# A change to a kernel

A Trainium2 kernel in Tile. Each change is traced through the code before it is run; then its result is given, and at the end why.

## The inputs

From the reference program:

~~~python
kernel_name = 'mk_macaron_d2_jaxref_r8_5c5668'
~~~

The reference program's inputs, by name, type and shape:

~~~text
L0_attn_x: float32 [4, 512, 128]
L0_attn_W_q: float32 [1024, 128]
L0_attn_W_k: float32 [1024, 128]
L0_attn_W_v: float32 [1024, 128]
L0_attn_W_o: float32 [128, 1024]
L0_ffn_Wg: float32 [128, 8]
L0_ffn_bg: float32 [8]
L0_ffn_W1: float32 [8, 128, 512]
L0_ffn_b1: float32 [8, 512]
L0_ffn_W2: float32 [8, 512, 128]
L0_ffn_b2: float32 [8, 128]
L1_attn_W_Q: float32 [128, 128]
L1_attn_W_K: float32 [128, 128]
L1_attn_W_V: float32 [128, 128]
L1_attn_W_K_prime: float32 [128, 128]
L1_attn_W_O: float32 [128, 128]
L1_attn_alpha: float32 []
L1_ffn_Wqkv: float32 [6, 128, 3072]
L1_ffn_q_scale: float32 [6, 64]
L1_ffn_k_scale: float32 [6, 64]
L1_ffn_Wo: float32 [6, 1024, 128]
L1_ffn_ln_g: float32 [6, 128]
L1_ffn_ln_b: float32 [6, 128]
L1_ffn_W1: float32 [6, 128, 682]
L1_ffn_b1: float32 [6, 682]
L1_ffn_W2: float32 [6, 341, 128]
L1_ffn_b2: float32 [6, 128]
~~~

## The kernel

This version passes the check below.

~~~python
import math
from functools import partial
from contextlib import ExitStack, contextmanager
import numpy as np
import concourse.bass as bass
import concourse.tile as tile
from concourse import mybir
F32 = mybir.dt.float32
FR = mybir.dt.float32r
BF16 = mybir.dt.bfloat16
AF = mybir.ActivationFunctionType
ALU = mybir.AluOpType
AX = mybir.AxisListType
NB, T, D = 4, 512, 128
DEPTH, HEADS, DH, WIN = 6, 16, 64, 32
NPAIR = HEADS // 2
NBLK = T // 128
E0, H0 = 8, 512
NEG = -1.0e30
LA = 3
def f32(ap):
    return ap.bitcast(F32)
class Net:
    def __init__(self, ctx, tc, t):
        self.tc, self.nc, self.t = tc, tc.nc, t
        en = ctx.enter_context
        self.cp = en(tc.tile_pool(name="cp", bufs=1))
        self.sb = self.ps = None
        self.dr = en(tc.tile_pool(name="dr", bufs=3, space=bass.MemoryType.DRAM))
        self.n = 0
        self.wd, self.saved = [], {}
        self.consts()
    @contextmanager
    def phase(self, name, px, lnset=True):
        self.px, self.lnset = px, lnset
        with self.tc.tile_pool(name=f"sb{name}", bufs=2) as sb, self.tc.tile_pool(
            name=f"ps{name}", bufs=1, space=bass.MemoryType.PSUM
        ) as ps:
            self.sb, self.ps = sb, ps
            yield
    def uid(self, s):
        self.n += 1
        return f"{s}{self.n}"
    def S(self, tag, shape, dt=F32, bufs=None):
        return self.sb.tile(shape, dt, tag=tag, name=self.uid(tag), bufs=bufs)
    def P(self, tag, bufs, shape=(128, 512)):
        return self.ps.tile(list(shape), F32, tag=tag, name=self.uid(tag), bufs=bufs)
    def PX(self, shape=(128, 512)):
        return self.P(*self.px, shape)
    def C(self, name, shape, dt=F32):
        return self.cp.tile(shape, dt, tag=name, name=name)
    def consts(self):
        nc, t = self.nc, self.t
        self.ident = self.C("ident", [128, 128])
        nc.sync.dma_start(self.ident, t["c_ident"])
        self.identb = self.C("identb", [128, 128], BF16)
        nc.vector.tensor_copy(self.identb, self.ident)
        cen = self.C("cen0", [128, 128])
        nc.sync.dma_start(cen, t["c_center"])
        self.cen = self.C("cen", [128, 128], FR)
        nc.vector.tensor_copy(self.cen, cen)
        self.ones = self.C("ones", [128, 128])
        nc.vector.memset(self.ones, 1.0 / 128.0)
        self.eps = self.C("eps", [128, 1])
        nc.vector.memset(self.eps, 1e-5)
        self.lnb = self.C("lnb", [128, 1])
        nc.vector.memset(self.lnb, 15.0 * math.log(2.0))
        self.mask = self.C("mask", [128, 2, 64], BF16)
        m32 = self.C("mask32", [128, 2, 64])
        nc.sync.dma_start(m32, t["c_mask"])
        nc.vector.tensor_copy(self.mask, m32)
        self.rope = self.C("rope", [128, NBLK, 8, 32])
        nc.sync.dma_start(self.rope, t["c_rope"])
        self.X = [self.C(f"x{b}", [128, T + 1]) for b in range(NB)]
        for b in range(NB):
            nc.vector.memset(self.X[b][:, 0:1], 0.0)
    def mm3(self, out, lh, ll, rh, rl, start=True, stop=True):
        mm = self.nc.tensor.matmul
        mm(out, lhsT=lh, rhs=rh, start=start, stop=False)
        mm(out, lhsT=lh, rhs=rl, start=False, stop=False)
        mm(out, lhsT=ll, rhs=rh, start=False, stop=stop)
    def split_shifted(self, b, tag, bufs=None):
        nc, x = self.nc, self.X[b]
        hi = self.S(tag + "h", [128, T], FR, bufs)
        lo = self.S(tag + "l", [128, T], FR, bufs)
        for r, o in ((slice(0, 64), 1), (slice(64, 128), 0)):
            nc.vector.tensor_copy(hi[r], x[r, o : o + T])
            nc.gpsimd.tensor_tensor(lo[r], x[r, o : o + T], f32(hi[r]), ALU.subtract)
        return hi, lo
    def split_plain(self, b, tag):
        nc, x = self.nc, self.X[b]
        hi = self.S(tag + "h", [128, T], FR, 1)
        lo = self.S(tag + "l", [128, T], FR, 1)
        nc.vector.tensor_copy(hi, x[:, 1 : T + 1])
        nc.gpsimd.tensor_tensor(lo, x[:, 1 : T + 1], f32(hi), ALU.subtract)
        return hi, lo
    def norm_from_split(self, hi, lo, g=None, bias=None, tag="xn"):
        nc = self.nc
        xc = self.PX()
        nc.tensor.matmul(xc, lhsT=self.cen, rhs=hi, start=True, stop=False)
        nc.tensor.matmul(xc, lhsT=self.cen, rhs=lo, start=False, stop=True)
        sq = self.S("ft", [128, T], bufs=3)
        qi = nc.scalar.activation(sq, xc, AF.Square)
        if self.lnset:
            with self.tc.issue_after(qi.ins):
                nc.scalar.preload_act_table_set("natural_log_exp_and_others")
        vp = self.PX()
        nc.tensor.matmul(vp, lhsT=self.ones, rhs=sq, start=True, stop=True)
        lnv = self.S("ft", [128, T], bufs=3)
        nc.scalar.activation(lnv, vp, AF.Ln, bias=self.eps)
        nc.scalar.activation(lnv, lnv, AF.Exp, scale=-0.5)
        xn = self.S("ft", [128, T], bufs=3)
        nc.vector.tensor_tensor(xn, xc, lnv, ALU.mult)
        if g is not None:
            nc.vector.tensor_scalar(xn, xn, g, bias, ALU.mult, ALU.add)
        return xn
    def split(self, src, tag, bufs=None):
        nc = self.nc
        hi = self.S(tag + "h", [128, T], FR, bufs)
        lo = self.S(tag + "l", [128, T], FR, bufs)
        nc.vector.tensor_copy(hi, src)
        nc.gpsimd.tensor_tensor(lo, src, f32(hi), ALU.subtract)
        return hi, lo
    def lt_prepare(self, l):
        nc, t = self.nc, self.t
        self.wd.append([self.dr.tile([128, 2, 512], F32, tag=f"wd{l}_{c}", name=f"wd{l}_{c}", bufs=1) for c in range(8)]
                       + [self.dr.tile([128, 2, 1152], F32, tag=f"wf{l}", name=f"wf{l}", bufs=1)])
        def plain(src, dst, n):
            raw = self.S("wraw", [128, 512])
            nc.sync.dma_start(raw[:, 0:n], src)
            wt = self.S("wprep", [128, 2, 512], FR)
            nc.scalar.copy(wt[:, 0, 0:n], raw[:, 0:n])
            nc.gpsimd.tensor_tensor(wt[:, 1, 0:n], raw[:, 0:n], f32(wt[:, 0, 0:n]), ALU.subtract)
            nc.sync.dma_start(dst, f32(wt[:, :, 0:n]))
        def fused(half):
            vo = self.S("wvo", [128, 4, 2, 128], bufs=1)
            nc.sync.dma_start(vo, t["wvo"][l, :, 4 * half : 4 * half + 4])
            for e in range(2):
                p = self.PX()
                r = slice(64 * e, 64 * e + 64)
                for j in range(4):
                    nc.tensor.matmul(p[:, 128 * j : 128 * j + 128], lhsT=vo[r, j, 0, :], rhs=vo[r, j, 1, :], start=True, stop=True)
                wt = self.S("wprep", [128, 2, 512], FR)
                nc.scalar.copy(wt[:, 0, :], p)
                nc.vector.tensor_tensor(wt[:, 1, :], p, f32(wt[:, 0, :]), ALU.subtract)
                nc.sync.dma_start(self.wd[l][4 + 2 * half + e], f32(wt))
        tasks = [partial(plain, t["wqk"][l, :, c * 512 : (c + 1) * 512], self.wd[l][c], 512) for c in range(4)]
        tasks += [partial(fused, half) for half in range(2)]
        tasks += [partial(plain, t["wffn"][l, :, 384 * c : 384 * c + 384], self.wd[l][8][:, :, 384 * c : 384 * c + 384], 384) for c in range(3)]
        return tasks
    def load512(self, l, c):
        wt = self.S("w512", [128, 2, 512], FR, bufs=10)
        self.nc.sync.dma_start(f32(wt), self.wd[l][c])
        return wt
    def lt_small(self, w, l):
        nc, t = self.nc, self.t
        col = self.S("wcol", [128, 9])
        nc.sync.dma_start(col, t["wcol"][l])
        w["col"] = col
        sc = self.S("wsc", [128, 8, 32], bufs=1)
        nc.sync.dma_start(sc, t["wsc"][l : l + 1].to_broadcast([128, 8, 32]))
        w["sc"] = sc
    def lt_table(self, w):
        tab = self.S("wtab", [128, NBLK, 8, 32], bufs=1)
        self.nc.gpsimd.tensor_tensor(tab, self.rope, w["sc"].unsqueeze(1).to_broadcast([128, NBLK, 8, 32]), ALU.mult)
        w["tab"] = tab
    def lt_ffn_weights(self, w, l):
        wf = self.S("wf", [128, 2, 1152], FR, bufs=1)
        self.nc.sync.dma_start(f32(wf), self.wd[l][8])
        w["ffn"] = wf
    def proj(self, w, b, i, hl):
        nc = self.nc
        hi, lo = hl
        cs = slice(128 * i, 128 * i + 128)
        hat = []
        ss = self.S("ss", [128, 2, 16])
        for z in range(2):
            h = self.S(f"hat{z}", [128, 16, 64], bufs=3)
            r = self.S("rot", [128, 16, 64], bufs=2)
            sq = self.S("sq", [128, 2, 16, 32], bufs=2)
            for half in range(2):
                p = self.PX()
                wt = w["qk"][2 * z + half]
                self.mm3(p, hi[:, cs], lo[:, cs], wt[:, 0, :], wt[:, 1, :])
                p3 = p.rearrange("p (h i) -> p h i", h=16)
                nc.scalar.activation(sq[:, half], p3, AF.Square)
                own = slice(32 * half, 32 * half + 32)
                oth = slice(32 - 32 * half, 64 - 32 * half)
                tb = lambda kk: w["tab"][:, i, 4 * z + kk : 4 * z + kk + 1, :].to_broadcast([128, 16, 32])
                nc.vector.tensor_tensor(h[:, :, own], p3, tb(2 * half), ALU.mult)
                nc.vector.tensor_tensor(r[:, :, oth], p3, tb(2 * half + 1), ALU.mult)
            nc.vector.tensor_reduce(ss[:, z, :], sq.rearrange("p a h i -> p h a i"), AX.XY, ALU.add)
            nc.gpsimd.tensor_tensor(h, h, r, ALU.add)
            hat.append(h)
        ssc = self.S("ssc", [128, 32])
        nc.vector.tensor_scalar(ssc, ss.rearrange("p a h -> p (a h)"), 1e-24, None, ALU.max)
        y = self.S("rn", [128, 2, 16])
        y2 = y.rearrange("p a h -> p (a h)")
        nc.scalar.activation(y2, ssc, AF.Ln, scale=float(2.0**30))
        nc.scalar.activation(y2, y2, AF.Exp, scale=-0.5, bias=self.lnb)
        u = self.S("rnu", [128, 32])
        nc.vector.tensor_tensor(u, y2, y2, ALU.mult)
        nc.vector.tensor_tensor(u, u, ssc, ALU.mult)
        nc.vector.tensor_scalar(u, u, -0.5, 1.5, ALU.mult, ALU.add)
        nc.vector.tensor_tensor(y2, y2, u, ALU.mult)
        for z in range(2):
            nc.gpsimd.tensor_tensor(hat[z], hat[z], y[:, z, :].unsqueeze(2).to_broadcast([128, 16, 64]), ALU.mult)
        return hat
    def vproj(self, w, i, hl):
        nc = self.nc
        hi, lo = hl
        cs = slice(128 * i, 128 * i + 128)
        base = self.vcur
        nxt = self.dr.tile([160, 2048], F32, tag="vd", name=self.uid("vd"))
        for c, wt in enumerate(w["vo"]):
            half, e = divmod(c, 2)
            p = self.PX()
            self.mm3(p, hi[:, cs], lo[:, cs], wt[:, 0, :], wt[:, 1, :])
            vs = self.S("vs", [128, 512], bufs=3)
            nc.scalar.copy(vs, p)
            c0 = 1024 * e + 512 * half
            nc.sync.dma_start(base[32:160, c0 : c0 + 512], vs)
            nc.sync.dma_start(nxt[0:32, c0 : c0 + 512], vs[96:128, :])
        V = [self.S("V", [128, 1024], bufs=6) for _ in range(4)]
        for wdw in range(4):
            src = base[32 * wdw : 32 * wdw + 64, :].rearrange("j (e n) -> e j n", e=2)
            nc.sync.dma_start(V[wdw], src)
        self.vcur = nxt
        return V
    def trans(self, hat, prev):
        nc = self.nc
        qT = self.S("qT", [128, 8, 128])
        kT = self.S("kT", [128, 8, 160], bufs=2)
        for z, dst in ((1, kT[:, :, 32:160]), (0, qT)):
            for g in range(2):
                p = self.P("t", 2, (128, 4, 128))
                for j in range(4):
                    pr = 4 * g + j
                    nc.tensor.transpose(p[:, j, :], hat[z][:, 2 * pr : 2 * pr + 2, :].rearrange("p h d -> p (h d)"), self.ident)
                nc.scalar.copy(dst[:, 4 * g : 4 * g + 4, :], p)
        if prev is not None:
            nc.gpsimd.tensor_scalar(kT[:, :, 0:32], prev[:, :, 128:160], 1.0, 0.0, ALU.mult, ALU.add)
        return qT, kT
    def scores(self, qT, kT, first):
        nc = self.nc
        Pm = self.S("Pm", [128, 8, 2, 64])
        sm = self.S("sm", [128, 8, 2])
        for e in range(2):
            s = self.P("s", 2, (128, 8, 64))
            m = 1 if first else 0
            nc.tensor.matmul(s, lhsT=self.identb, rhs=self.mask[:, m : m + 1, :].to_broadcast([128, 8, 64]), start=True, stop=True, skip_group_check=True)
            r = slice(64 * e, 64 * e + 64)
            for p in range(8):
                for w in range(4):
                    c0 = 32 if (first and w == 0) else 0
                    nc.tensor.matmul(
                        s[32 * w : 32 * w + 32, p, c0:64], lhsT=qT[r, p, 32 * w : 32 * w + 32],
                        rhs=kT[r, p, 32 * w + c0 : 32 * w + 64], start=False, stop=True,
                        tile_position=(64 * e, 32 * w), skip_group_check=True)
            mx = self.S("mx", [128, 8])
            nc.vector.tensor_reduce(mx, s, AX.X, ALU.max)
            nc.vector.tensor_tensor(Pm[:, :, e, :], s, mx.unsqueeze(2).to_broadcast([128, 8, 64]), ALU.subtract)
            nc.scalar.activation(Pm[:, :, e, :], Pm[:, :, e, :], AF.Exp, scale=8.0)
            nc.vector.tensor_reduce(sm[:, :, e], Pm[:, :, e, :], AX.X, ALU.add)
        nc.vector.reciprocal(sm, sm)
        nc.gpsimd.tensor_tensor(Pm, Pm, sm.unsqueeze(3).to_broadcast([128, 8, 2, 64]), ALU.mult)
        return Pm
    def attend(self, b, i, Pm, V):
        nc = self.nc
        PT = self.S("PT", [128, 8, 128])
        for g in range(2):
            p = self.P("t", 2, (128, 4, 128))
            for j in range(4):
                nc.tensor.transpose(p[:, j, :], Pm[:, 4 * g + j].rearrange("p e k -> p (e k)"), self.ident)
            nc.scalar.copy(PT[:, 4 * g : 4 * g + 4, :], p)
        o = self.P("o", 1, (128, 128))
        for p in range(8):
            for w in range(4):
                nc.tensor.matmul(
                    o[32 * w : 32 * w + 32, :], lhsT=PT[:, p, 32 * w : 32 * w + 32], rhs=V[w][:, 128 * p : 128 * p + 128],
                    start=(p == 0), stop=(p == 7), tile_position=(0, 32 * w), skip_group_check=True)
        ob = self.S("ob", [128, 128])
        nc.scalar.copy(ob, o)
        pt = self.P("t", 2, (128, 4, 128))
        nc.tensor.transpose(pt[:, 0, :], ob, self.ident)
        xs = self.X[b][:, 1 + 128 * i : 129 + 128 * i]
        nc.vector.tensor_tensor(xs, pt[:, 0, :], xs, ALU.add)
    def ffn_steps(self, w, b):
        nc = self.nc
        st = {}
        def norm():
            hi, lo = self.split_shifted(b, "xn", 1)
            xn = self.norm_from_split(hi, lo, w["col"][:, 6:7], w["col"][:, 7:8])
            st["x"] = self.split(xn, "xn", 1)
            st["h"] = []
        def inner():
            xh, xl = st["x"]
            for c in range(3):
                ps = []
                for k in (3 + c, c):
                    p = self.PX()
                    ws = slice(128 * k, 128 * k + 128)
                    self.mm3(p, w["ffn"][:, 0, ws], w["ffn"][:, 1, ws], xh, xl)
                    ps.append(p)
                gl = self.S("ft", [128, T], bufs=3)
                gi = nc.scalar.activation(gl, ps[0], AF.Gelu, bias=w["col"][:, 3 + c : 4 + c])
                pr = self.S("ft", [128, T], bufs=3)
                nc.vector.scalar_tensor_tensor(pr, ps[1], w["col"][:, c : c + 1], gl, ALU.add, ALU.mult)
                st["h"].append(self.split(pr, f"ph{c}", 1))
            with self.tc.issue_after(gi.ins):
                nc.scalar.preload_act_table_set("natural_log_exp_and_others")
        def outer():
            y = self.PX()
            for c in range(3):
                ws = slice(768 + 128 * c, 896 + 128 * c)
                h, l = st["h"][c]
                self.mm3(y, w["ffn"][:, 0, ws], w["ffn"][:, 1, ws], h, l, c == 0, c == 2)
            x = self.X[b][:, 1 : T + 1]
            nc.vector.scalar_tensor_tensor(x, y, w["col"][:, 8:9], x, ALU.add, ALU.add)
        return [norm, inner, outer]
    def local_transformer(self, depth=DEPTH):
        nc = self.nc
        self.vcur = self.dr.tile([160, 2048], F32, tag="vd", name=self.uid("vd"))
        z = self.S("vs", [128, 512], bufs=3)
        nc.vector.memset(z[0:32], 0.0)
        for c in range(4):
            nc.sync.dma_start(self.vcur[0:32, 512 * c : 512 * c + 512], z[0:32])
        seq = [(l, b, i) for l in range(depth) for b in range(NB) for i in range(NBLK)]
        W, hl, hats, Vs, qk, pm = {}, {}, {}, {}, {}, {}
        todo = []
        N = len(seq)
        nc.scalar.preload_act_table_set("natural_log_exp_and_others")
        last = (NB - 1, NBLK - 1)
        def load_qk(l, cs):
            if l < depth:
                w = W.setdefault(l, {"qk": [], "vo": []})
                w["qk"] += [self.load512(l, c) for c in cs]
        def load_vo(l):
            if l < depth:
                W[l]["vo"] = [self.load512(l, c) for c in range(4, 8)]
        load_qk(0, range(4))
        load_vo(0)
        self.lt_small(W[0], 0)
        for n in range(-LA, N):
            if n + LA < N:
                l, b, i = seq[n + LA]
                if i == 0:
                    hl[l, b] = self.split_shifted(b, "xs")
                if (b, i) == (0, 0):
                    self.lt_table(W[l])
                if (b, i) == (0, 3):
                    self.lt_ffn_weights(W[l], l)
                hats[n + LA] = self.proj(W[l], b, i, hl[l, b])
                if (b, i) == (3, 1):
                    load_qk(l + 1, range(2))
                    if l + 1 < depth:
                        self.lt_small(W[l + 1], l + 1)
                if (b, i) == last:
                    load_qk(l + 1, range(2, 4))
            if 0 <= n + 1 < N:
                l, b, i = seq[n + 1]
                qT, kT = self.trans(hats.pop(n + 1), qk[n][1] if i else None)
                qk[n + 1] = (qT, kT)
                qk.pop(n - 1, None)
                pm[n + 1] = self.scores(qT, kT, i == 0)
                Vs[n + 1] = self.vproj(W[l], i, hl[l, b])
                if (b, i) == last:
                    load_vo(l + 1)
            if n >= 0:
                l, b, i = seq[n]
                self.attend(b, i, pm.pop(n), Vs.pop(n))
                if todo:
                    todo.pop(0)()
                if i == NBLK - 1:
                    todo += self.ffn_steps(W[l], b)
        for s in todo:
            s()
    def normed(self, b, tag="xn"):
        hi, lo = self.split_plain(b, "sp")
        return self.norm_from_split(hi, lo, tag=tag)
    def enter_lt(self, b):
        nc = self.nc
        d = self.dr.tile([128, T], F32, tag=f"sv{b}", name=self.uid("sv"), bufs=1)
        x = self.X[b][:, 1 : T + 1]
        nc.sync.dma_start(d, x)
        xn = self.normed(b)
        nc.vector.tensor_copy(x, xn)
        self.saved[b] = d
    def leave_lt(self, out=None):
        nc = self.nc
        for b in range(NB):
            s = self.S("sv", [128, T])
            nc.sync.dma_start(s, self.saved[b])
            x = self.X[b][:, 1 : T + 1]
            nc.vector.scalar_tensor_tensor(x, x, 0.5, s, ALU.mult, ALU.add)
            if out is not None:
                nc.sync.dma_start(out[b], x)
    def moe_weights(self):
        nc, t = self.nc, self.t
        self.mw = []
        for e in range(E0):
            w = self.S("mw", [128, 2, 1024], FR, bufs=E0)
            for c in range(2):
                raw = self.S("wraw", [128, 512])
                nc.sync.dma_start(raw, t["moe_w"][e, :, 512 * c : 512 * c + 512])
                cs = slice(512 * c, 512 * c + 512)
                nc.vector.tensor_copy(w[:, 0, cs], raw)
                nc.gpsimd.tensor_tensor(w[:, 1, cs], raw, f32(w[:, 0, cs]), ALU.subtract)
            self.mw.append(w)
        self.mg = self.S("mg", [128, E0], bufs=1)
        nc.sync.dma_start(self.mg, t["moe_g"])
        self.mbg = self.S("mbg", [E0, 1], bufs=1)
        nc.sync.dma_start(self.mbg, t["moe_bg"])
        self.mb = self.S("mb", [128, E0, 5], bufs=1)
        nc.sync.dma_start(self.mb, t["moe_b"])
    def gate(self, b):
        nc = self.nc
        xn = self.normed(b)
        lg = self.PX()
        nc.tensor.matmul(lg[0:E0, :], lhsT=self.mg, rhs=xn, start=True, stop=True)
        pr = self.S("mpr", [E0, T], bufs=1)
        nc.scalar.activation(pr, lg[0:E0, :], AF.Sigmoid, bias=self.mbg)
        wt = self.S("mwt", [E0, T], bufs=1)
        nc.vector.scalar_tensor_tensor(wt, pr, 0.5, pr, ALU.is_gt, ALU.mult)
        wd = self.dr.tile([E0, T], F32, tag="mwd", name=self.uid("mwd"), bufs=2)
        nc.sync.dma_start(wd, wt)
        return wd, self.split(xn, "mx")
    def expert_in(self, e, wd, xs):
        nc = self.nc
        wb = self.S("mwb", [128, T], bufs=3)
        nc.sync.dma_start(wb, wd[e : e + 1, :].to_broadcast([128, T]))
        hs = []
        for c in range(4):
            p = self.P("x", 4)
            ws = slice(128 * c, 128 * c + 128)
            self.mm3(p, self.mw[e][:, 0, ws], self.mw[e][:, 1, ws], *xs)
            h = self.S("mh", [128, T])
            hh = self.S("mhh", [128, T], FR, bufs=9)
            hl = self.S("mhl", [128, T], FR, bufs=9)
            b1 = self.mb[:, e, c : c + 1]
            nc.scalar.activation(hh, p, AF.Relu, bias=b1)
            nc.vector.tensor_scalar(h, p, b1, 0.0, ALU.add, ALU.max)
            (nc.gpsimd if c % 2 else nc.vector).tensor_tensor(hl, h, f32(hh), ALU.subtract)
            hs.append((hh, hl))
        return hs, wb
    def expert_out(self, b, e, hs, wb, acc):
        nc = self.nc
        y = self.P("y", 2)
        for c in range(4):
            ws = slice(512 + 128 * c, 640 + 128 * c)
            self.mm3(y, self.mw[e][:, 0, ws], self.mw[e][:, 1, ws], *hs[c], c == 0, c == 3)
        b2 = self.mb[:, e, 4:5]
        if e == 0:
            nc.vector.scalar_tensor_tensor(acc, y, b2, wb, ALU.add, ALU.mult)
        else:
            tm = self.S("mt", [128, T])
            nc.vector.scalar_tensor_tensor(tm, y, b2, wb, ALU.add, ALU.mult)
            nc.gpsimd.tensor_tensor(acc, acc, tm, ALU.add)
        if e == E0 - 1:
            x = self.X[b][:, 1 : T + 1]
            nc.vector.scalar_tensor_tensor(x, acc, 0.5, x, ALU.mult, ALU.add)
    def lin_weights(self):
        nc, t = self.nc, self.t
        self.lw = {}
        for k in ("lin_q", "lin_k", "lin_v", "lin_o"):
            w = self.S(k, [128, 8, 128], bufs=1)
            nc.sync.dma_start(w, t[k])
            self.lw[k] = w
    def linear_steps(self, b):
        nc, w = self.nc, self.lw
        mm = nc.tensor.matmul
        st = {}
        def big():
            return self.S("lbig", [128, 8, 128])
        def start():
            st["xn"] = self.normed(b)
        def gram():
            xn = st["xn"]
            p = self.PX((128, 4, 128))
            for i in range(4):
                nc.tensor.transpose(p[:, i, :], xn[:, 128 * i : 128 * i + 128], self.ident)
            xt = self.S("lxt", [128, 4, 128], bufs=1)
            nc.scalar.copy(xt, p)
            g = self.PX((128, 128))
            for i in range(4):
                mm(g, lhsT=xt[:, i, :], rhs=xt[:, i, :], start=(i == 0), stop=(i == 3))
            st["g"] = self.S("lg", [128, 128])
            nc.vector.tensor_copy(st["g"], g)
        def values():
            t1 = st["t1"] = big()
            for c in range(2):
                p = self.PX((128, 4, 128))
                mm(p, lhsT=st["g"], rhs=w["lin_v"][:, 4 * c : 4 * c + 4, :], start=True, stop=True)
                nc.scalar.copy(t1[:, 4 * c : 4 * c + 4, :], p)
        def keys():
            kv = st["kv"] = big()
            for c in range(2):
                p = self.PX((128, 4, 128))
                for j in range(4):
                    mm(p[:, j, :], lhsT=st["t1"][:, 4 * c + j, :], rhs=w["lin_k"][:, 4 * c + j, :], start=True, stop=True)
                nc.vector.tensor_copy(kv[:, 4 * c : 4 * c + 4, :], p)
        def outs():
            us = st["u"] = big()
            for c in range(2):
                p = self.PX((128, 4, 128))
                for e in range(2):
                    r = slice(64 * e, 64 * e + 64)
                    for j in range(4):
                        mm(p[r, j, :], lhsT=st["kv"][r, 4 * c + j, 64 * e : 64 * e + 64], rhs=w["lin_o"][r, 4 * c + j, :],
                           start=True, stop=True, tile_position=(64 * e, 64 * e))
                nc.scalar.activation(us[:, 4 * c : 4 * c + 4, :], p, AF.Copy, scale=0.125)
        def queries():
            m = self.PX((128, 128))
            for j in range(8):
                mm(m, lhsT=w["lin_q"][:, j, :], rhs=st["u"][:, j, :], start=(j == 0), stop=(j == 7))
            st["m"] = self.S("lg", [128, 128])
            nc.vector.tensor_copy(st["m"], m)
        def finish():
            o = self.PX()
            mm(o, lhsT=st["m"], rhs=st["xn"], start=True, stop=True)
            x = self.X[b][:, 1 : T + 1]
            nc.vector.tensor_tensor(x, o, x, ALU.add)
        return [start, gram, values, keys, outs, queries, finish]
    def first_half(self):
        side = []
        for l in range(DEPTH):
            side += self.lt_prepare(l)
        gates = {}
        def gate(k):
            gates[k] = self.gate(k % NB)
        units = 2 * NB * E0
        at = {}
        for k in range(1, 2 * NB):
            at.setdefault(E0 * k - 4, []).append(partial(gate, k))
        for b in range(NB):
            for j, f in enumerate(self.linear_steps(b)):
                at.setdefault(E0 * (b + 1) + 2 + min(j, 5), []).append(f)
            if b < NB - 1:
                at.setdefault(E0 * (NB + b + 1) + 2, []).append(partial(self.enter_lt, b))
        gate(0)
        pend = None
        accs = {}
        for n in range(units):
            k, e = divmod(n, E0)
            if e == 0:
                accs[k] = self.S("macc", [128, T])
            cur = (k % NB, e, *self.expert_in(e, *gates[k]), accs[k])
            if pend:
                self.expert_out(*pend)
            pend = cur
            for f in at.get(n, []):
                f()
            if n > 1 and side:
                side.pop(0)()
        self.expert_out(*pend)
        for f in side:
            f()
        self.enter_lt(NB - 1)
    def two_weights(self):
        nc, t = self.nc, self.t
        self.tw = self.S("tw", [128, 5, 128], bufs=1)
        nc.sync.dma_start(self.tw, t["two_w"])
        al = self.S("tal", [128, 2], bufs=1)
        nc.sync.dma_start(al[:, 0:1], t["alpha"].to_broadcast([128, 1]))
        nc.vector.tensor_scalar(al[:, 1:2], al[:, 0:1], -1.0, 1.0, ALU.mult, ALU.add)
        self.tal = al
        f = self.S("tk", [12, T], bufs=1)
        nc.sync.dma_start(f, t["c_two"].rearrange("a b t -> (a b) t"))
        fb = self.S("tkb", [12, T], BF16, bufs=1)
        nc.vector.tensor_copy(fb, f)
        self.tsel = self.dr.tile([2, 6, T], BF16, tag="tsel", name="tsel", bufs=1)
        nc.sync.dma_start(self.tsel.rearrange("a b t -> (a b) t"), fb)
    def parts3(self, src, tag, rows):
        nc = self.nc
        out = []
        cur = src
        for k in range(3):
            p = self.S(f"{tag}{k}", [rows, T], BF16, bufs=1)
            nc.scalar.copy(p, cur)
            out.append(p)
            if k < 2:
                r = self.S(f"{tag}r{k}", [rows, T], bufs=1)
                nc.gpsimd.tensor_tensor(r, cur, p, ALU.subtract)
                cur = r
        return out
    def two_attention(self):
        nc, w = self.nc, self.tw
        mm = nc.tensor.matmul
        order = {"q": (0, 1, 0, 1, 0, 2), "k": (0, 0, 1, 1, 2, 0), "p": (0, 0, 1, 1, 2, 0)}
        for b in range(NB):
            xn = self.normed(b)
            st = {}
            for z, nme in enumerate(("q", "k", "p")):
                p = self.P("m", 1, (128, 2, T))
                mm(p[:, 0, :], lhsT=w[:, z, :], rhs=xn, start=True, stop=True)
                f = self.S("tf", [128, T])
                nc.scalar.activation(f, p[:, 0, :], AF.Copy, scale=(1.0 / math.sqrt(8.0) if nme == "q" else 1.0))
                dd = self.dr.tile([3, 128, T], BF16, tag="td", name=self.uid("td"), bufs=3)
                for k, a in enumerate(self.parts3(f, "tp", 128)):
                    nc.sync.dma_start(dd[k], a)
                s = self.S("ts" + nme, [128, 8, T], BF16)
                for e in range(2):
                    for k, v in enumerate(order[nme]):
                        nc.sync.dma_start(s[64 * e + 8 * k : 64 * e + 8 * k + 8],
                                          dd[v].rearrange("(p e d) t -> e d p t", e=2, d=8)[e])
                    if nme != "q":
                        nc.sync.dma_start(s[64 * e + 48 : 64 * e + 54],
                                          self.tsel[0 if nme == "k" else 1].unsqueeze(1).to_broadcast([6, 8, T]))
                st[nme] = s
            va = self.S("tva", [128, 4, HEADS, 32])
            nc.gpsimd.memset(va, 0.0)
            nc.gpsimd.memset(va[:, :, :, 8:9], 1.0)
            for i in range(4):
                p = self.P("m", 1, (128, 2, T))
                mm(p[:, 0, 0:128], lhsT=xn[:, 128 * i : 128 * i + 128], rhs=w[:, 3, :], start=True, stop=True)
                nc.scalar.copy(va[:, i, :, 0:8], p[:, 0, 0:128].rearrange("p (h d) -> p h d", h=HEADS))
            nm = self.S("tnm", [128, 4, 2, HEADS])
            for i in range(4):
                for h in range(HEADS):
                    p = self.P("m", 1, (128, 2, T))
                    r = slice(64 * (h % 2), 64 * (h % 2) + 48)
                    for z, nme in enumerate(("k", "p")):
                        mm(p[:, z, :], lhsT=st["q"][r, h // 2, 128 * i : 128 * i + 128], rhs=st[nme][r, h // 2, :], start=True, stop=True)
                    nc.vector.tensor_reduce(nm[:, i, :, h], p, AX.X, ALU.max, negate=True)
            nt = self.P("o", 2)
            for i in range(4):
                nc.tensor.transpose(nt[0:32, 128 * i : 128 * i + 128], nm[:, i].rearrange("p z h -> p (z h)"), self.ident)
            nf = self.S("tnf", [32, T])
            nc.scalar.copy(nf, nt[0:32, :])
            dn = self.dr.tile([3, 32, T], BF16, tag="tdn", name=self.uid("tdn"), bufs=2)
            for k, a in enumerate(self.parts3(nf, "tn", 32)):
                nc.sync.dma_start(dn[k], a)
            for e in range(2):
                for z in range(2):
                    r0 = 64 * e + 48 + 3 * z
                    nc.sync.dma_start(st["q"][r0 : r0 + 3], dn[:, 16 * z : 16 * z + 16, :].rearrange("k (p e) t -> e k p t", e=2)[e])
            res = self.S("tres", [128, 4, HEADS, 8])
            for z, nme in enumerate(("k", "p")):
                for g in range(4):
                    o = self.P("o", 2)
                    for kt in range(4):
                        for hh in range(2):
                            s = self.P("s", 2, (128, 2, T))
                            for j in range(2):
                                h = 4 * g + 2 * hh + j
                                r = slice(64 * j, 64 * j + 54)
                                mm(s[:, j, :], lhsT=st[nme][r, h // 2, 128 * kt : 128 * kt + 128], rhs=st["q"][r, h // 2, :], start=True, stop=True)
                            ex = self.S("tex", [128, 2, T], bufs=4)
                            nc.scalar.activation(ex, s, AF.Exp)
                            for j in range(2):
                                c = 2 * hh + j
                                mm(o[32 * c : 32 * c + 32, :], lhsT=va[:, kt, 4 * g + c, :], rhs=ex[:, j, :], start=(kt == 0), stop=(kt == 3),
                                   tile_position=(0, 32 * c), skip_group_check=True)
                    of = self.S("tof", [128, T])
                    nc.vector.tensor_copy(of, o)
                    pt = self.P("o", 2, (128, 4, 128))
                    for i in range(4):
                        nc.tensor.transpose(pt[:, i, :], of[:, 128 * i : 128 * i + 128], self.ident)
                    pv = pt.rearrange("p i (h c) -> p i h c", h=4)
                    rc = self.S("trc", [128, 4, 4])
                    nc.vector.reciprocal(rc, pv[:, :, :, 8])
                    nc.vector.tensor_scalar(rc, rc, self.tal[:, z : z + 1], None, ALU.mult)
                    rb = rc.unsqueeze(3).to_broadcast([128, 4, 4, 8])
                    dst = res[:, :, 4 * g : 4 * g + 4, :]
                    if z == 0:
                        nc.vector.tensor_tensor(dst, pv[:, :, :, 0:8], rb, ALU.mult)
                    else:
                        tm = self.S("ttm", [128, 4, 4, 8])
                        nc.vector.tensor_tensor(tm, pv[:, :, :, 0:8], rb, ALU.mult)
                        nc.gpsimd.tensor_tensor(dst, dst, tm, ALU.add)
            pt = self.P("o", 2, (128, 4, 128))
            for i in range(4):
                nc.tensor.transpose(pt[:, i, :], res[:, i].rearrange("p h d -> p (h d)"), self.ident)
            rt = self.S("trt", [128, T])
            nc.scalar.copy(rt, pt.rearrange("p i c -> p (i c)"))
            y = self.P("o", 2)
            mm(y, lhsT=w[:, 4, :], rhs=rt, start=True, stop=True)
            x = self.X[b][:, 1 : T + 1]
            nc.vector.tensor_tensor(x, y, x, ALU.add)
    def whole(self, out):
        nc = self.nc
        for b in range(NB):
            nc.sync.dma_start(self.X[b][:, 1 : T + 1], self.t["x"][b])
        with self.phase("a", ("z", 2)):
            self.moe_weights()
            self.lin_weights()
            self.first_half()
        for last in (False, True):
            if last:
                with self.phase("e", ("x", 3)):
                    for b in range(NB):
                        self.enter_lt(b)
            with self.phase("b", ("x", 3), False):
                self.local_transformer()
            with self.phase("l", ("x", 3)):
                self.leave_lt(out if last else None)
            if not last:
                with self.phase("c", ("o", 2)):
                    self.two_weights()
                    self.two_attention()
def const_arrays():
    half = np.arange(0, DH, 2, dtype=np.float32)
    inv = (np.float32(1.0) / np.float32(10000.0) ** (half / np.float32(DH))).astype(np.float32)
    tt = np.arange(T, dtype=np.float32)
    fr = (tt[:, None] * inv[None, :]).astype(np.float32)
    base = ((half + np.float32(0.4 * DH)) / np.float32(1.4 * DH)).astype(np.float32)
    power = ((tt - np.float32(T // 2)) / np.float32(WIN // 2)).astype(np.float32)
    sc = (base[None, :] ** power[:, None]).astype(np.float32)
    cos, sin = np.cos(fr).astype(np.float32), np.sin(fr).astype(np.float32)
    rope = np.zeros((T, 8, 32), np.float32)
    for z, s in ((0, sc), (1, (np.float32(1.0) / sc).astype(np.float32))):
        rope[:, 4 * z + 0] = cos * s
        rope[:, 4 * z + 1] = sin * s
        rope[:, 4 * z + 2] = cos * s
        rope[:, 4 * z + 3] = -(sin * s)
    rope = rope.reshape(NBLK, 128, 8, 32).transpose(1, 0, 2, 3)
    r = np.arange(128)[:, None] % 32
    k = np.arange(32)[None, :]
    mask = np.zeros((128, 2, 64), np.float32)
    mask[:, :, 0:32] = np.where(k >= r, 0.0, NEG)[:, None, :]
    mask[:, :, 32:64] = np.where(k <= r, 0.0, NEG)[:, None, :]
    mask[0:32, 1, 0:32] = NEG
    two = np.zeros((2, 6, T), np.float32)
    two[0, 0:3] = 1.0
    two[1, 3:6] = 1.0
    return {
        "c_ident": np.eye(128, dtype=np.float32),
        "c_center": (np.eye(128) - 1.0 / 128).astype(np.float32),
        "c_mask": mask,
        "c_rope": np.ascontiguousarray(rope),
        "c_two": two,
    }
def lay_out(inp):
    g = {k: np.asarray(v) for k, v in inp.items()}
    a = dict(const_arrays())
    a["x"] = np.ascontiguousarray(g["L0_attn_x"].reshape(NB, T, D).transpose(0, 2, 1))
    qkv = g["L1_ffn_Wqkv"].reshape(DEPTH, D, 3, HEADS, 2, 32)
    a["wqk"] = np.ascontiguousarray(qkv[:, :, 0:2].transpose(0, 1, 2, 4, 3, 5)).reshape(DEPTH, D, 2048)
    wv = qkv[:, :, 2].reshape(DEPTH, D, NPAIR, 128).transpose(0, 3, 2, 1)
    wo = g["L1_ffn_Wo"].reshape(DEPTH, NPAIR, 128, D).transpose(0, 2, 1, 3)
    a["wvo"] = np.ascontiguousarray(np.stack([wv, wo], axis=3))
    inner = g["L1_ffn_W2"].shape[1]
    w1 = np.zeros((DEPTH, D, 2, 384), np.float32)
    w1[..., :inner] = g["L1_ffn_W1"].reshape(DEPTH, D, 2, inner)
    w2 = np.zeros((DEPTH, 384, D), np.float32)
    w2[:, :inner] = g["L1_ffn_W2"]
    w2 = w2.reshape(DEPTH, 3, 128, D).transpose(0, 2, 1, 3).reshape(DEPTH, 128, 384)
    a["wffn"] = np.concatenate([w1.reshape(DEPTH, D, 768), w2], axis=2)
    b1 = np.zeros((DEPTH, 2, 384), np.float32)
    b1[..., :inner] = g["L1_ffn_b1"].reshape(DEPTH, 2, inner)
    b1 = b1.reshape(DEPTH, 6, 128).transpose(0, 2, 1)
    cols = np.stack([g["L1_ffn_ln_g"], g["L1_ffn_ln_b"], g["L1_ffn_b2"]], axis=2)
    a["wcol"] = np.ascontiguousarray(np.concatenate([b1, cols], axis=2))
    sc = np.zeros((DEPTH, 8, 32), np.float32)
    for z, nme in ((0, "L1_ffn_q_scale"), (1, "L1_ffn_k_scale")):
        s = g[nme].reshape(DEPTH, 2, 32)
        sc[:, 4 * z + 0] = s[:, 0]
        sc[:, 4 * z + 1] = s[:, 0]
        sc[:, 4 * z + 2] = s[:, 1]
        sc[:, 4 * z + 3] = s[:, 1]
    a["wsc"] = sc
    w1 = g["L0_ffn_W1"]
    w2 = g["L0_ffn_W2"].reshape(E0, 4, 128, D).transpose(0, 2, 1, 3).reshape(E0, 128, 512)
    a["moe_w"] = np.ascontiguousarray(np.concatenate([w1, w2], axis=2))
    a["moe_g"] = np.ascontiguousarray(g["L0_ffn_Wg"])
    a["moe_bg"] = np.ascontiguousarray(g["L0_ffn_bg"].reshape(E0, 1))
    b1 = g["L0_ffn_b1"].reshape(E0, 4, 128).transpose(2, 0, 1)
    b2 = g["L0_ffn_b2"].transpose(1, 0)[:, :, None]
    a["moe_b"] = np.ascontiguousarray(np.concatenate([b1, b2], axis=2))
    a["lin_v"] = np.ascontiguousarray(g["L0_attn_W_v"].T).reshape(D, 8, 128)
    a["lin_k"] = np.ascontiguousarray(g["L0_attn_W_k"].T).reshape(D, 8, 128)
    a["lin_q"] = np.ascontiguousarray(g["L0_attn_W_q"].reshape(8, 128, D).transpose(1, 0, 2))
    a["lin_o"] = np.ascontiguousarray(g["L0_attn_W_o"].T.reshape(8, 128, D).transpose(1, 0, 2))
    names = ("Q", "K", "K_prime", "V", "O")
    a["two_w"] = np.ascontiguousarray(np.stack([g["L1_attn_W_" + n].T for n in names], axis=1))
    a["alpha"] = np.ascontiguousarray(g["L1_attn_alpha"].reshape(1, 1))
    return a
def kernel(**inputs):
    import concourse.bacc as bacc
    from concourse.bass_utils import run_bass_kernel_spmd
    arrays = lay_out(inputs)
    nc = bacc.Bacc("TRN2", target_bir_lowering=False, num_devices=1)
    t = {k: nc.dram_tensor(k, v.shape, mybir.dt.from_np(v.dtype), kind="ExternalInput").ap() for k, v in arrays.items()}
    out = nc.dram_tensor("out", (NB, D, T), F32, kind="ExternalOutput").ap()
    with tile.TileContext(nc) as tc, ExitStack() as ctx:
        Net(ctx, tc, t).whole(out)
    r = run_bass_kernel_spmd(nc, [arrays], core_ids=[0])
    return np.ascontiguousarray(r.results[0]["out"].transpose(0, 2, 1))
~~~

## The check

Each version is built for the chip and then run in the instruction-level simulator with its race detector on. The run must end, and the outputs must be finite and agree with the reference within bounds. A version can fail by a data race, a semaphore race, a deadlock, NaN or inf, wrong values, a read of memory that it has not written, or a refusal by the build. The simulator fills memory that was never written with NaN and refuses most reads of bytes that still belong to an earlier tile. Tile gives a tile its slot at its first write; tiles of one tag take their slots in the order in which the code first writes them, while other ready work may be reordered; a deadlock over slots is found when the kernel is built.

## Change 1, to the kernel above

~~~diff
--- before.py
+++ after.py
@@ -583,48 +583,49 @@
                 nc.gpsimd.tensor_tensor(r, cur, p, ALU.subtract)
                 cur = r
         return out
-    def two_attention(self):
+    def two_prepare(self, b, st):
         nc, w = self.nc, self.tw
         mm = nc.tensor.matmul
         order = {"q": (0, 1, 0, 1, 0, 2), "k": (0, 0, 1, 1, 2, 0), "p": (0, 0, 1, 1, 2, 0)}
-        for b in range(NB):
-            xn = self.normed(b)
-            st = {}
-            for z, nme in enumerate(("q", "k", "p")):
-                p = self.P("m", 1, (128, 2, T))
-                mm(p[:, 0, :], lhsT=w[:, z, :], rhs=xn, start=True, stop=True)
-                f = self.S("tf", [128, T])
-                nc.scalar.activation(f, p[:, 0, :], AF.Copy, scale=(1.0 / math.sqrt(8.0) if nme == "q" else 1.0))
-                dd = self.dr.tile([3, 128, T], BF16, tag="td", name=self.uid("td"), bufs=3)
-                for k, a in enumerate(self.parts3(f, "tp", 128)):
-                    nc.sync.dma_start(dd[k], a)
-                s = self.S("ts" + nme, [128, 8, T], BF16)
-                for e in range(2):
-                    for k, v in enumerate(order[nme]):
-                        nc.sync.dma_start(s[64 * e + 8 * k : 64 * e + 8 * k + 8],
-                                          dd[v].rearrange("(p e d) t -> e d p t", e=2, d=8)[e])
-                    if nme != "q":
-                        nc.sync.dma_start(s[64 * e + 48 : 64 * e + 54],
-                                          self.tsel[0 if nme == "k" else 1].unsqueeze(1).to_broadcast([6, 8, T]))
-                st[nme] = s
+        def start():
+            st["xn"] = self.normed(b)
+        def operand(z, nme):
+            p = self.PX()
+            mm(p, lhsT=w[:, z, :], rhs=st["xn"], start=True, stop=True)
+            f = self.S("tf", [128, T])
+            nc.scalar.activation(f, p, AF.Copy, scale=(1.0 / math.sqrt(8.0) if nme == "q" else 1.0))
+            dd = self.dr.tile([3, 128, T], BF16, tag="td", name=self.uid("td"), bufs=3)
+            for k, a in enumerate(self.parts3(f, "tp", 128)):
+                nc.sync.dma_start(dd[k], a)
+            s = self.S("ts" + nme, [128, 8, T], BF16)
+            for e in range(2):
+                for k, v in enumerate(order[nme]):
+                    nc.sync.dma_start(s[64 * e + 8 * k : 64 * e + 8 * k + 8],
+                                      dd[v].rearrange("(p e d) t -> e d p t", e=2, d=8)[e])
+                if nme != "q":
+                    nc.sync.dma_start(s[64 * e + 48 : 64 * e + 54],
+                                      self.tsel[0 if nme == "k" else 1].unsqueeze(1).to_broadcast([6, 8, T]))
+            st[nme] = s
+        def values():
             va = self.S("tva", [128, 4, HEADS, 32])
             nc.gpsimd.memset(va, 0.0)
             nc.gpsimd.memset(va[:, :, :, 8:9], 1.0)
             for i in range(4):
-                p = self.P("m", 1, (128, 2, T))
-                mm(p[:, 0, 0:128], lhsT=xn[:, 128 * i : 128 * i + 128], rhs=w[:, 3, :], start=True, stop=True)
-                nc.scalar.copy(va[:, i, :, 0:8], p[:, 0, 0:128].rearrange("p (h d) -> p h d", h=HEADS))
-            nm = self.S("tnm", [128, 4, 2, HEADS])
+                p = self.PX()
+                mm(p[:, 0:128], lhsT=st["xn"][:, 128 * i : 128 * i + 128], rhs=w[:, 3, :], start=True, stop=True)
+                nc.scalar.copy(va[:, i, :, 0:8], p[:, 0:128].rearrange("p (h d) -> p h d", h=HEADS))
+            st["va"] = va
+            st["nm"] = self.S("tnm", [128, 4, 2, HEADS])
+        def maxima(i, h):
+            r = slice(64 * (h % 2), 64 * (h % 2) + 48)
+            for z, nme in enumerate(("k", "p")):
+                p = self.P("m", 3)
+                mm(p, lhsT=st["q"][r, h // 2, 128 * i : 128 * i + 128], rhs=st[nme][r, h // 2, :], start=True, stop=True)
+                nc.vector.tensor_reduce(st["nm"][:, i, z, h : h + 1], p, AX.X, ALU.max, negate=True)
+        def rows():
+            nt = self.PX()
             for i in range(4):
-                for h in range(HEADS):
-                    p = self.P("m", 1, (128, 2, T))
-                    r = slice(64 * (h % 2), 64 * (h % 2) + 48)
-                    for z, nme in enumerate(("k", "p")):
-                        mm(p[:, z, :], lhsT=st["q"][r, h // 2, 128 * i : 128 * i + 128], rhs=st[nme][r, h // 2, :], start=True, stop=True)
-                    nc.vector.tensor_reduce(nm[:, i, :, h], p, AX.X, ALU.max, negate=True)
-            nt = self.P("o", 2)
-            for i in range(4):
-                nc.tensor.transpose(nt[0:32, 128 * i : 128 * i + 128], nm[:, i].rearrange("p z h -> p (z h)"), self.ident)
+                nc.tensor.transpose(nt[0:32, 128 * i : 128 * i + 128], st["nm"][:, i].rearrange("p z h -> p (z h)"), self.ident)
             nf = self.S("tnf", [32, T])
             nc.scalar.copy(nf, nt[0:32, :])
             dn = self.dr.tile([3, 32, T], BF16, tag="tdn", name=self.uid("tdn"), bufs=2)
@@ -634,49 +635,100 @@
                 for z in range(2):
                     r0 = 64 * e + 48 + 3 * z
                     nc.sync.dma_start(st["q"][r0 : r0 + 3], dn[:, 16 * z : 16 * z + 16, :].rearrange("k (p e) t -> e k p t", e=2)[e])
-            res = self.S("tres", [128, 4, HEADS, 8])
-            for z, nme in enumerate(("k", "p")):
-                for g in range(4):
-                    o = self.P("o", 2)
-                    for kt in range(4):
-                        for hh in range(2):
-                            s = self.P("s", 2, (128, 2, T))
-                            for j in range(2):
-                                h = 4 * g + 2 * hh + j
-                                r = slice(64 * j, 64 * j + 54)
-                                mm(s[:, j, :], lhsT=st[nme][r, h // 2, 128 * kt : 128 * kt + 128], rhs=st["q"][r, h // 2, :], start=True, stop=True)
-                            ex = self.S("tex", [128, 2, T], bufs=4)
-                            nc.scalar.activation(ex, s, AF.Exp)
-                            for j in range(2):
-                                c = 2 * hh + j
-                                mm(o[32 * c : 32 * c + 32, :], lhsT=va[:, kt, 4 * g + c, :], rhs=ex[:, j, :], start=(kt == 0), stop=(kt == 3),
-                                   tile_position=(0, 32 * c), skip_group_check=True)
-                    of = self.S("tof", [128, T])
-                    nc.vector.tensor_copy(of, o)
-                    pt = self.P("o", 2, (128, 4, 128))
-                    for i in range(4):
-                        nc.tensor.transpose(pt[:, i, :], of[:, 128 * i : 128 * i + 128], self.ident)
-                    pv = pt.rearrange("p i (h c) -> p i h c", h=4)
-                    rc = self.S("trc", [128, 4, 4])
-                    nc.vector.reciprocal(rc, pv[:, :, :, 8])
-                    nc.vector.tensor_scalar(rc, rc, self.tal[:, z : z + 1], None, ALU.mult)
-                    rb = rc.unsqueeze(3).to_broadcast([128, 4, 4, 8])
-                    dst = res[:, :, 4 * g : 4 * g + 4, :]
-                    if z == 0:
-                        nc.vector.tensor_tensor(dst, pv[:, :, :, 0:8], rb, ALU.mult)
-                    else:
-                        tm = self.S("ttm", [128, 4, 4, 8])
-                        nc.vector.tensor_tensor(tm, pv[:, :, :, 0:8], rb, ALU.mult)
-                        nc.gpsimd.tensor_tensor(dst, dst, tm, ALU.add)
-            pt = self.P("o", 2, (128, 4, 128))
+        head = [start] + [partial(operand, z, n) for z, n in enumerate(("q", "k", "p"))] + [values]
+        return head, [partial(maxima, i, h) for h in range(HEADS) for i in range(4)], rows
+    def two_main(self, b, st):
+        nc, w = self.nc, self.tw
+        mm = nc.tensor.matmul
+        res = {}
+        def scores(z, g, kt):
+            nme = "kp"[z]
+            if kt == 0:
+                res["o"] = self.P("o", 2)
+                if "r" not in res:
+                    res["r"] = self.S("tres", [128, 4, HEADS, 8])
+            for c in range(4):
+                s = self.P("s", 2)
+                h = 4 * g + c
+                r = slice(64 * (c % 2), 64 * (c % 2) + 54)
+                mm(s, lhsT=st[nme][r, h // 2, 128 * kt : 128 * kt + 128], rhs=st["q"][r, h // 2, :], start=True, stop=True)
+                ex = self.S("tex", [128, T], bufs=10)
+                nc.scalar.activation(ex, s, AF.Exp)
+                res[kt, c] = ex
+        def values(z, g, kt):
+            o = res["o"]
+            for c in range(4):
+                mm(o[32 * c : 32 * c + 32, :], lhsT=st["va"][:, kt, 4 * g + c, :], rhs=res.pop((kt, c)), start=(kt == 0), stop=(kt == 3),
+                   tile_position=(0, 32 * c), skip_group_check=True)
+        def collect(z, g, o):
+            of = self.S("tof", [128, T])
+            nc.scalar.copy(of, o)
+            pt = self.PX((128, 4, 128))
             for i in range(4):
-                nc.tensor.transpose(pt[:, i, :], res[:, i].rearrange("p h d -> p (h d)"), self.ident)
+                nc.tensor.transpose(pt[:, i, :], of[:, 128 * i : 128 * i + 128], self.ident)
+            pv = pt.rearrange("p i (h c) -> p i h c", h=4)
+            rc = self.S("trc", [128, 4, 4])
+            nc.vector.reciprocal(rc, pv[:, :, :, 8])
+            nc.vector.tensor_scalar(rc, rc, self.tal[:, z : z + 1], None, ALU.mult)
+            rb = rc.unsqueeze(3).to_broadcast([128, 4, 4, 8])
+            dst = res["r"][:, :, 4 * g : 4 * g + 4, :]
+            if z == 0:
+                nc.vector.tensor_tensor(dst, pv[:, :, :, 0:8], rb, ALU.mult)
+            else:
+                tm = self.S("ttm", [128, 4, 4, 8])
+                nc.vector.tensor_tensor(tm, pv[:, :, :, 0:8], rb, ALU.mult)
+                nc.gpsimd.tensor_tensor(dst, dst, tm, ALU.add)
+        def finish():
+            pt = self.PX((128, 4, 128))
+            for i in range(4):
+                nc.tensor.transpose(pt[:, i, :], res["r"][:, i].rearrange("p h d -> p (h d)"), self.ident)
             rt = self.S("trt", [128, T])
             nc.scalar.copy(rt, pt.rearrange("p i c -> p (i c)"))
-            y = self.P("o", 2)
+            y = self.PX()
             mm(y, lhsT=w[:, 4, :], rhs=rt, start=True, stop=True)
             x = self.X[b][:, 1 : T + 1]
             nc.vector.tensor_tensor(x, y, x, ALU.add)
+        steps = []
+        late = None
+        for z in range(2):
+            for g in range(4):
+                for kt in range(4):
+                    steps.append(partial(scores, z, g, kt))
+                    if late:
+                        steps += late
+                        late = None
+                    late = [partial(values, z, g, kt)]
+                    if kt == 3:
+                        late.append(lambda z=z, g=g: collect(z, g, res["o"]))
+        return steps, late + [finish]
+    def two_attention(self):
+        sts = [{} for _ in range(NB)]
+        head, mx, rows = self.two_prepare(0, sts[0])
+        for f in head + mx + [rows]:
+            f()
+        tail = []
+        for b in range(NB):
+            steps, end = self.two_main(b, sts[b])
+            side = []
+            if b + 1 < NB:
+                head, mx, rows = self.two_prepare(b + 1, sts[b + 1])
+                side = head + mx
+            n = len(steps)
+            done = 0
+            for j, f in enumerate(steps):
+                f()
+                if j == 3:
+                    for g in tail:
+                        g()
+                want = len(side) * (j + 1) // n
+                while done < want:
+                    side[done]()
+                    done += 1
+            tail = end
+            if b + 1 < NB:
+                rows()
+        for g in tail:
+            g()
     def whole(self, out):
         nc = self.nc
         for b in range(NB):
@@ -695,7 +747,7 @@
             with self.phase("l", ("x", 3)):
                 self.leave_lt(out if last else None)
             if not last:
-                with self.phase("c", ("o", 2)):
+                with self.phase("c", ("n", 1)):
                     self.two_weights()
                     self.two_attention()
 def const_arrays():
~~~

### Trace

1. The diff, in order.
 - `two_attention` becomes `two_prepare(b, st)`: closures `start`, `operand`, `values`, `maxima`, `rows`. PSUM tag "m" was one tile of two banks and is now `self.P("m", 3)` of one bank. The operand and value projections move to `self.PX()`. `tnm` is written one column per reduce.
 - `two_main(b, st)` holds `scores`, `values`, `collect`, `finish`. Tag "s" goes from 2 x 2 banks to 2 x 1. `tex` goes from 4 tiles of [128,2,512] to 10 of [128,512]. `o` is kept in `res["o"]`. Transposes and `y` go to `PX`.
 - The step list delays `values` and `collect` by one score step.
 - The new `two_attention` interleaves batch b+1's preparation with batch b's main part.
 - `whole` changes phase c from `("o", 2)` to `("n", 1)`, so `PX` is a tag "n" with a single slot.

2. PSUM space. Tags in phase c: m 3, o 2, s 2, n 1. Each tile is [128,512] fp32 or [128,4,128] fp32, 2 KiB per partition, one bank. The sum is 3+2+2+1 = 8, and PSUM has 8 banks per partition as the Trainium skill's PSUM page states. It fits exactly, with none left over.

3. SBUF space. `tex` was 4 x 4096 = 16384 bytes and is 10 x 2048 = 20480, a growth of 4096. The largest other tags are `tsq`, `tsk`, `tsp` at 2 x 8192 each (49152) and `tva` at 2 x 8192. Constants are about 15 KiB, and the rest is a few KiB per tag, so the total is around 150 KiB against about 208 usable. No refusal comes from space.

4. Operands of `two_prepare`. `tensor_reduce(st["nm"][:, i, z, h : h + 1], p, AX.X, ...)` reduces [128,512] to [128,1] on VectorE, one PSUM input, legal. Over i 0..3, h 0..15 and z 0..1 all 128 columns of `tnm` are written before `rows` transposes them. The contraction rows 0..47 (or 64..111) of `ts*` are filled by six 8-row DMAs. Rows 48..53 of `ts` "q" are written by `rows`, which is called before the next `two_main` steps are issued. These reads have writers.

5. `PX` with one slot: which users hold two `PX` tiles at once? Going through them: `operand` takes one tile and releases it after the activation. `values` takes one per i, read by `nc.scalar.copy`. `rows`, `collect` and `finish` each finish one tile before the next is first written; in `finish`, `pt` is read into `rt` and only then is `y` written. None of these nests.

6. The remaining user is `start`: `st["xn"] = self.normed(b)`, which calls `norm_from_split`, unchanged by the diff but reading `self.px`. Its lines are:
 - `xc = self.PX()`, first written by `nc.tensor.matmul(xc, lhsT=self.cen, rhs=hi, ...)`: takes the only slot of "n".
 - `qi = nc.scalar.activation(sq, xc, AF.Square)`: first reader of `xc`.
 - `vp = self.PX()`, first written by `nc.tensor.matmul(vp, lhsT=self.ones, rhs=sq, ...)`: needs a slot of "n".
 - `nc.scalar.activation(lnv, vp, AF.Ln, ...)` and the Exp: need `vp`.
 - `nc.vector.tensor_tensor(xn, xc, lnv, ALU.mult)`: the last reader of `xc`, needing `lnv`.
 Can `xc` give its slot back before `vp` is written? A tile is released only after all its accessors. The multiply is an accessor of `xc`, it depends on `lnv`, `lnv` on `vp`, and the first write of `vp` waits for the slot that `xc` holds. The cycle closes: `vp` matmul -> release of `xc` -> multiply -> `lnv` -> `vp` matmul. With bufs=1 there is no second slot.

7. Does any order of scheduling escape it? Reordering other ready work frees nothing, because no other instruction owns the "n" slot. The order inside the cycle is fixed by data. Before the change `("o", 2)` gave `xc` and `vp` one slot each. Other phases use ("z", 2) or ("x", 3), so the cycle belongs to phase c alone. It is met on the first call, `two_prepare(0, ...)` with `head[0] = start`, before any new scores step.

8. Another place: the delayed steps. The list begins scores(0,0,0), scores(0,0,1), values(0,0,0), scores(0,0,2), values(0,0,1), scores(0,0,3), values(0,0,2), scores(0,1,0), values(0,0,3), collect(0,0). At scores(0,1,0) the branch `if kt == 0: res["o"] = self.P("o", 2)` rebinds `res["o"]`. Which tile does values(0,0,3) then write? `o = res["o"]` is read at call time, so it is the tile of group 1, with `start=False`. The lambda `collect(z, g, res["o"])` also evaluates `res["o"]` late and collects group 1's tile, which holds only the kt=3 part added to, or overwriting, whatever the bank and its written-bits held. The partial sums of kt 0..2 in the first tile are never read. A middle trip, (0,2)->(0,3), repeats it. Only (1,3), where no further kt=0 follows in that batch, adds its kt=3 part to the tile then bound and collects it, and even that tile is disturbed by the previous group. This is a fault of values, or a read of stale PSUM, in any run that starts.

9. `tex` at the batch seam: the last four `ex` of batch b wait for `tail` at j == 3, and batch b+1 issues scores(0,0,0) and scores(0,0,1) before, 12 tiles against 10 slots. The tail's value matmuls need only `ex`, `va` and an already placed `o`, so they are ready work that can go ahead of the blocked exponentials; no cycle is shown here.

10. DRAM tags: `td` is declared with bufs=3 and `tdn` with bufs=2; their readers are ordinary DMAs issued right after the writes. No further cycle.

11. Weighing. Two faults stand. The rebinding of `res["o"]` would spoil the attention output, but only in a run. The single "n" slot makes `norm_from_split` wait on itself on every schedule, and a slot deadlock is found when the kernel is built, so it comes first. The forecast is a deadlock reported by the build at the first norm of phase c, with `vp` waiting for the slot of `xc`.

Verdict before the run: it deadlocks (chance of passing: 2 in 100).

### Result

The version deadlocked.

~~~text
DeadlockException: Deadlock detected!
Tile sph7401_33441 (needed by I-33443, InstTensorCopy from kernel.py::94) is waiting for a slot of tag 'sph' of pool 'sbc' (bufs=1); all of that tag's slots are held by sph6936_32174.
Tile n6746_31611 (needed by I-31612, InstMatmult from kernel.py::108) is waiting for a slot of tag 'n' of pool 'psc' (bufs=1); all of that tag's slots are held by n6744_31605.
Tile tva7458_33622 (needed by I-33623, InstMemset from kernel.py::611) is waiting for a slot of tag 'tva' of pool 'sbc' (bufs=2); all of that tag's slots are held by tva6776_31715, tva6986_32328.
If the tiles on a line above must be live at the same time, raise bufs= for their tag or give some of them another tag.
  line 837, in kernel: with tile.TileContext(nc) as tc, ExitStack() as ctx:
~~~

## Trying a fix

Step 6 found it: n6746_31611 is `vp`, waiting for n6744_31605, `xc`, in tag n with bufs=1, set by `("n", 1)`. The repair needs a second bank, taken from "m", the `res["o"]` binding of step 8, and slots for the twelve `tex` tiles of step 9.

~~~diff
--- before.py
+++ after.py
@@ -620,5 +620,5 @@
             r = slice(64 * (h % 2), 64 * (h % 2) + 48)
             for z, nme in enumerate(("k", "p")):
-                p = self.P("m", 3)
+                p = self.P("m", 2)
                 mm(p, lhsT=st["q"][r, h // 2, 128 * i : 128 * i + 128], rhs=st[nme][r, h // 2, :], start=True, stop=True)
                 nc.vector.tensor_reduce(st["nm"][:, i, z, h : h + 1], p, AX.X, ALU.max, negate=True)
@@ -645,5 +645,5 @@
             nme = "kp"[z]
             if kt == 0:
-                res["o"] = self.P("o", 2)
+                res["o", z, g] = self.P("o", 2)
                 if "r" not in res:
                     res["r"] = self.S("tres", [128, 4, HEADS, 8])
@@ -653,9 +653,9 @@
                 r = slice(64 * (c % 2), 64 * (c % 2) + 54)
                 mm(s, lhsT=st[nme][r, h // 2, 128 * kt : 128 * kt + 128], rhs=st["q"][r, h // 2, :], start=True, stop=True)
-                ex = self.S("tex", [128, T], bufs=10)
+                ex = self.S("tex", [128, T], bufs=12)
                 nc.scalar.activation(ex, s, AF.Exp)
                 res[kt, c] = ex
         def values(z, g, kt):
-            o = res["o"]
+            o = res["o", z, g]
             for c in range(4):
                 mm(o[32 * c : 32 * c + 32, :], lhsT=st["va"][:, kt, 4 * g + c, :], rhs=res.pop((kt, c)), start=(kt == 0), stop=(kt == 3),
@@ -700,5 +700,5 @@
                     late = [partial(values, z, g, kt)]
                     if kt == 3:
-                        late.append(lambda z=z, g=g: collect(z, g, res["o"]))
+                        late.append(lambda z=z, g=g: collect(z, g, res["o", z, g]))
         return steps, late + [finish]
     def two_attention(self):
@@ -748,5 +748,5 @@
                 self.leave_lt(out if last else None)
             if not last:
-                with self.phase("c", ("n", 1)):
+                with self.phase("c", ("n", 2)):
                     self.two_weights()
                     self.two_attention()
~~~

`xc` and `vp` get one slot each, and PSUM stays at 2+2+2+2 = 8 banks. Each group writes and collects its own `o`; two slots suffice, since a group is collected before the next one's first value matmul. `tex` grows by 4096 bytes per partition to cover twelve live tiles, within the space left. `tva` and the operand tiles free their slots in code order before reuse. An unseen fault in the interleaved batches remains the risk. Chance of passing: 90 in 100.

The patched version passed the check.

The pass confirms the build's deadlock gone, though not on a chip; the patch cures it and gives up the third "m" bank. Copying `xc` to SBUF was another place. The `res` and `tex` edits were not tested alone. "The repair needs" slots for twelve is unproven: step 9 shows no cycle. "Collected before the next one's first value matmul" fails at the seam: `tail` follows the next batch's values(0,0,0); two slots still suffice.

## Why change 1 failed

The deciding rule is Tile's: a tile's slot is released only after all its accessors, also those that stand in the code after the next tile of the tag. The lines of `norm_from_split` are the same in the passing kernel, where `("o", 2)` protected them with a slot for each of the two tiles.

On a chip. The build stops while the instructions are being ordered, so no program exists and nothing reaches a chip.

The trace in hindsight. Step 6 decided it, and step 7 rightly ruled out reordering. Two side claims need correcting.

Step 8: "even that tile is disturbed by the previous group". The stray kt=3 writes come before values(1,3,0), whose `start=(kt == 0)` overwrites them; all four kt parts of group (1,3) then land in that tile.

Step 9: "issues scores(0,0,0) and scores(0,0,1) before". `steps[3]` is scores(0,0,2), so three score steps precede the tail. With the last four of the batch before, 4+12 = 16 `tex` tiles are written, but values(0,0,0) reads four of them in between, so at most twelve are live in code order.

Step 8's other fault, the rebound `res["o"]`, is real in the code, but no run showed it: the build stopped first, and the patched version keys the tile by `z` and `g`. The pass does not settle step 9's doubt about ten slots, because the patched version has twelve.

To carry over. When a change gives a shared PSUM helper such as `PX` a tag with fewer slots, check every function that draws on it, the unchanged ones too, for a tile that has a later use which depends on further tiles of the same tag. If they must be live at the same time and the tag has too few slots for all of them, the first write of one of them waits for a release that cannot come.
